# A change to a kernel

A Trainium2 kernel in raw Bass. Each change is traced through the code before it is run; then its result is given, and at the end why.

## The inputs

From the reference program:

~~~python
kernel_name = 'mk_vit_tower_d1_tok_img1024_r4_e47d9e'
~~~

The reference program's inputs, by name, type and shape:

~~~text
x: float32 [64, 3, 96, 96]
L0_tok_cls_token: float32 [1, 1, 256]
L0_tok_cls_pos_embedding: float32 [1, 1, 256]
L0_tok_ln1_g: float32 [768]
L0_tok_ln1_b: float32 [768]
L0_tok_W: float32 [768, 256]
L0_tok_bias: float32 [256]
L0_tok_ln2_g: float32 [256]
L0_tok_ln2_b: float32 [256]
L0_attn_Wqkv: float32 [256, 768]
L0_attn_bqkv: float32 [768]
L0_attn_Wout: float32 [256, 256]
L0_attn_bout: float32 [256]
L0_ffn_W1: float32 [1024, 256]
L0_ffn_b1: float32 [1024]
L0_ffn_W2: float32 [256, 1024]
L0_ffn_b2: float32 [256]
~~~

## The kernel

This version passes the check below. Parts that the changes do not touch are left out, as marked.

~~~python
from contextlib import ExitStack
from itertools import chain
import numpy as np
import concourse.bass as bass
from concourse import mybir
ALU = mybir.AluOpType
ACT = mybir.ActivationFunctionType
AX = mybir.AxisListType
F32 = mybir.dt.float32
BF16 = mybir.dt.bfloat16
B, CH, IMG, PS = 64, 3, 96, 16
HP = IMG // PS
TOK = HP * HP + 1
D = 256
NH, HD = 16, 16
F = 1024
PD = CH * PS * PS
KP = PD // 128
NT = B * TOK // 128
RL = B * TOK - 128 * NT
COLS = B * TOK
NP = B // 2
PW = 2 * TOK
K3 = 3 * TOK
SPAN = 64 + TOK
V3 = 3 * TOK
VW = HD + 1
HG = 6
LAG = 9
# ... lines 30 to 32 left out
NW = F * D
def head_order():
    return [4 * r + 2 * c + e for c in range(2) for r in range(4) for e in range(2)]
def shape_constants():
    token = np.minimum(128 * np.arange(NT + 1)[None, :] + np.arange(128)[:, None], B * TOK - 1)
    pos = (token % TOK).astype(np.float32)
    inv = (1.0 / np.float32(10000.0) ** (np.arange(0, HD, 2, dtype=np.float32) / np.float32(HD))).astype(np.float32)
    ang = pos[:, :, None] * np.concatenate([inv, inv])
    cos, sin = np.cos(ang), np.sin(ang)
    sin[:, :, :HD // 2] *= -1
    row = np.arange(128)
    vmask = (row[:, None] // TOK == np.arange(NH)[None, :] % 3)
    pmask = (row[:, None] // HD) % 2 == np.arange(2)[None, :]
# ... lines 46 to 50 left out
    for r in range(K3):
# ... lines 52 to 57 left out
FTAB = 128 + NH + 2 + 2 + 2 + TOK + D
NTAB = FTAB + 2 * (NT + 1) * HD
def live(t, n):
    return not isinstance(t, int) or 0 <= t < n
# ... lines 62 to 69 left out
def vit_block(nc, a, out):
    with ExitStack() as ctx:
# ... lines 72 to 75 left out
        tab = sb("tab", [128, NTAB])
        ident = tab[:, 0:128]
        vmask_o, pmask_o = 128, 128 + NH
        taken_o = pmask_o + 2
        patch_o, cls_o, hot_o, pe_o = taken_o + 2, taken_o + 3, taken_o + 4, taken_o + 4 + TOK
        cos_o, sin_o = FTAB, FTAB + (NT + 1) * HD
        w_in = sb("w_in", [128, KP, D])
        byp = sb("byp", [128, 2 * KP + 2])
        b1n, g1, b_v = byp[:, 0:KP], byp[:, KP:2 * KP], byp[:, 2 * KP:2 * KP + 2]
        wide = sb("wide", [128, 2 * D + F])
        g2, fb1, fb2 = wide[:, 0:D], wide[:, D:D + F], wide[:, D + F:2 * D + F]
        w_qk = sb("w_qk", [128, 2, 2 * D])
        w_v = sb("w_v", [128, 2, D])
        w_o = sb("w_o", [128, 2, D])
        w1t = sb("w1t", [128, 2, F], BF16)
        w2t = sb("w2t", [128, 8, D], BF16)
        pos_rows = sb("pos_rows", [K3, 5 * D], BF16)
        PE_ROWS, C_ROWS, QK_ROWS, O_ROWS = (0, D), (D, 2 * D), (2 * D, 4 * D), (4 * D, 5 * D)
        hot = sb("hot", [K3, COLS], BF16)
        onesf = sb("onesf", [128, 128])
        ones_c = sb("ones_c", [128, 1])
        nhalf = sb("nhalf", [128, 1])
# ... lines 98 to 106 left out
        hnT = sb("hnT", [128, 2, COLS])
# ... lines 108 to 124 left out
        w_raw, offs, brow, bhi, bres, bmid = carve(early, [
            ([KP, D], F32), ([7 * D], F32), ([2 * D], F32), ([5 * D], BF16), ([5 * D], F32), ([5 * D], BF16)])
        cls0, cls1, b2n, bfix, qko = (offs[0:K3, a * D:b * D] for a, b in ((0, 1), (1, 2), (2, 3), (3, 4), (4, 7)))
        pix = ximg[:, :, :].rearrange("p t n -> p (t n)")
        GPX = 6 * PD
        w1, w2 = carve(pix[:, 0:GPX], [([2, F], F32), ([8, D], F32)])
        *hd, n2T0, n2T1 = carve(pix[:, 0:GPX], 3 * [([F], F32)] + 2 * [([8, 128], BF16)])
        n2T = (n2T0, n2T1)
        later = carve(pix[:, GPX:NT * PD], 2 * [
            ([2, PW], F32), ([2, 2, PW], F32), ([NH], F32), ([NH * TOK], F32), ([HG, 128], F32), ([2, 2, V3], F32),
            ([2, NH * VW], F32), ([NH], F32), ([D], F32),
            ([2, 128], BF16), ([D], F32)])
# ... lines 137 to 143 stand in the diff
            "w_abs w_tot w_sc w_rc w_q w_done "
            "a_init a_stage s_ready s_max s_sub s_exp p_turned bank5 p5_evac p_evac v_evac v_turned v_block "
            "o_ready o_rec o_norm o_canvas "
            "m_set z_ready r_sum r_stat r_aggr r_var r_rstd r_nmr r_norm r_amax r_xs r_rc r_dsc r_rnd r_bias n_turned "
            "n_evac f_ready f_sum f_gelu f_amax f_xs f_rc f_dsc f_rnd f_turned f_evac e_ready e_out "
            "stored0 stored1"
        ).split()
        S = {n: sem(n) for n in names}
        ld_x = [sem(f"ld_x{t}") for t in range(NT + 1)]
        def cols(canvas, t, n):
            return canvas[:, :, bass.ds(128 * t, n)]
        def spread_row(v, n, parts=128):
            return bass.AP(v.tensor, v.offset, [[0, parts], [1, n]])
# ... lines 157 to 159 left out
        xT = two("xT", [128, KP, 128])
# ... lines 161 to 169 left out
        def rows(t):
            return RL if isinstance(t, int) and t == NT else 128
        def war(eng, s, t, behind=2):
            if not isinstance(t, int) or t >= behind:
                eng.wait_ge(S[s], t - behind + 1)
        def apart(eng, s, n):
            eng.wait_ge(s, n)
            eng.sem_inc(S["apart"], 1)
        ps_xT = bass.AP(ps, 0, [[4096, 128], [128, KP], [1, 128]])
        def ps_y(u):
# ... lines 180 to 186 stand in the diff
        ps_p5 = ps[:, 5, 0:SPAN]
        ps_aT = ps[:, 5, 128:128 + 2 * SPAN].rearrange("p (m c) -> p m c", m=2)
        ps_v = ps[:, 5, 352:352 + 2 * PW].rearrange("p (m c) -> p m c", m=2)
        ps_vT = ps[:, 6, :]
        ps_w = ps[:, 2, D:D + 2]
        ps_o = ps[:, 7, 0:NH * VW].rearrange("p (h c) -> p h c", c=VW)
        ps_z = ps[:, 0, 0:D]
        ps_nT = ps[:, 1, 0:D].rearrange("p (k c) -> p k c", k=2)
        ps_f = bass.AP(ps, 1024, [[4096, 128], [1, F]])
        ps_n2T = bass.AP(ps, 2048, [[4096, 128], [128, 8], [1, 128]])
        def ps_e(u):
            return ps[:, 6 + u, 0:D]
        A_FIRST, A_LAST = 6, NP
        block = ctx.enter_context(nc.Block())
        @block.sync
        def _(sp):
            def load_x(t):
                n = rows(t)
# ... lines 205 to 216 stand in the diff
            sp.wait_ge(S["x_norm"], 6)
            sp.dma_start(w1[:], a["W1"].rearrange("(k p) n -> p k n", p=128)).then_inc(S["ld_f1"], 16)
            sp.dma_start(w2[:], a["W2"].rearrange("(k p) n -> p k n", p=128)).then_inc(S["ld_f2"], 16)
            flat_out = out.rearrange("b t d -> (b t) d")
            for t in range(NT + 1):
                sp.wait_ge(S["e_out"], t + 1)
                n = rows(t)
                sp.dma_start(flat_out[128 * t:128 * t + n, :], ob[t % 2][0:n, :]).then_inc(S[f"stored{t % 2}"], 16)
            sp.wait_ge(S["stored0"], 16 * (NT // 2 + 1))
            sp.wait_ge(S["stored1"], 16 * (NT // 2))
# ... lines 227 to 233 stand in the diff
                                   start=(k == 0), stop=(k == KP - 1))
                mm.then_inc(S["crow"], 1)
            def add_rows(dst, t, which, only=False):
                a0, a1 = which
                return pe.matmul(dst, hot[:, bass.ds(128 * t, rows(t))], pos_rows[:, a0:a1], start=only, stop=True)
            def turn_pixels(t):
                pe.wait_ge(S["x_norm"], t + 1)
                war(pe, "x_evac", t, 1)
                n = rows(t)
                for k in range(KP):
                    mm = pe.transpose(ps_xT[:, k, 0:n], xn[t % 2][0:n, 128 * k:128 * k + 128], ident[0:n, 0:n])
                mm.then_inc(S["x_turned"], 1)
            def patch_product(t):
                pe.wait_ge(S["x_evac"], t + 1)
                war(pe, "y_mid", t)
                if t == 0:
                    pe.wait_ge(S["wg_done"], 2)
                n, dst = rows(t), ps_y(t % 2)
                for k in range(KP):
                    pe.matmul(dst[0:n, :], xT[t % 2][:, k, 0:n], w_in[:, k, :], start=(k == 0), stop=False)
# ... lines 254 to 261 stand in the diff
                add_rows(ps_pos[0:rows(t), :], t, PE_ROWS, only=True).then_inc(S["pos_ready"], 1)
            def turn_h(t):
                pe.wait_ge(S["h_norm"], t + 1)
                war(pe, "h_canvas", t, 1)
                n = rows(t)
                for k in range(2):
                    mm = pe.transpose(ps_hT[:, k, 0:n], hn[t % 2][0:n, 128 * k:128 * k + 128], ident[0:n, 0:n])
# ... lines 269 to 282 stand in the diff
                n = rows(t)
                for k in range(4):
                    mm = pe.transpose(ps_qkT[:, k, 0:n], qr[t % 2][0:n, 128 * k:128 * k + 128], ident[0:n, 0:n])
                mm.then_inc(S["qk_turned"], 1)
            def weight_total():
# ... lines 288 to 293 stand in the diff
                if live(s - LAG - 2, NT + 1):
                    turn_qk(s - LAG - 2)
                if live(s - 1, NT + 1):
                    if s == 15:
                        weight_total()
                    patch_product(s - 1)
                if live(s, NT + 1):
                    turn_pixels(s)
                if live(s - LAG, NT + 1):
# ... lines 303 to 321 stand in the diff
                war(pe, "s_sub", p, 1)
                for c in range(2):
                    for r in range(4):
                        for i in range(2):
                            lhs = qst[u][32 * r:32 * r + 32, c, TOK * i:TOK * i + TOK]
                            rhs = kst[u][32 * r:32 * r + 32, :, c, TOK * i:TOK * i + TOK]
                            o0 = 2 * TOK * c
                            dst = ps[64 * i:64 * i + TOK, r, o0:o0 + 2 * TOK].rearrange("p (e t) -> p e t", e=2)
                            mm = pe.matmul(dst, lhs, rhs, start=True, stop=True)
                mm.then_inc(S["s_ready"], 1)
            def values(p, u):
                for m in range(2):
                    for k in range(2):
                        mm = pe.matmul(ps_v[:, m, :], w_v[:, k, 128 * m:128 * m + 128],
                                       hnT[:, k, bass.ds(PW * p, PW)], start=(k == 0), stop=(k == 1))
                return mm
            def turn_probs(p, u):
                pe.wait_ge(S["s_exp"], p + 1)
                war(pe, "p_evac", p, 1)
# ... lines 341 to 345 left out
            def turn_values(p, u):
                pe.wait_ge(S["v_evac"], p + 1)
                war(pe, "v_block", p, 1)
# ... lines 349 to 353 left out
            def attend(p, u):
# ... lines 355 to 357 left out
                war(pe, "o_norm", p, 1)
                for g in range(HG):
                    n = 3 * VW if g < HG - 1 else VW
                    k = V3 if g < HG - 1 else TOK
                    for i in range(2):
                        mm = pe.matmul(ps[64 * i:64 * i + TOK, 7, 3 * VW * g:3 * VW * g + n],
# ... lines 364 to 372 left out
            def attention_step(s, u):
                if live(s, NP) and not (isinstance(s, int) and s == 0):
# ... lines 375 to 396 left out
            patch_step(NT + LAG + 1)
            patch_step(NT + LAG + 2)
            pe.wait_ge(S["ld_v"], 16)
            pe.wait_ge(S["qk_canvas"], NT + 1)
            steps(pe, attention_step, A_FIRST, A_LAST, NP + 1)
            pe.wait_ge(S["ld_o"], 16)
            pe.wait_ge(S["w_done"], 2)
            def out_product(t):
                pe.wait_ge(S["o_canvas"], min(NP, (128 * t + 127) // PW + 1))
                war(pe, "r_sum", t, 1)
# ... lines 407 to 409 left out
                add_rows(ps_z[0:n, :], t, O_ROWS).then_inc(S["z_ready"], 1)
            def turn_n(t):
                pe.wait_ge(S["r_rnd"], t + 1)
                war(pe, "n_evac", t, 1)
# ... lines 414 to 417 left out
            def up(t):
                pe.wait_ge(S["n_evac"], t + 1)
                war(pe, "f_sum", t, 1)
# ... lines 421 to 426 left out
            def turn_hidden(t):
                pe.wait_ge(S["f_rnd"], t + 1)
                war(pe, "f_evac", t, 1)
# ... lines 430 to 433 left out
            def down(t):
                pe.wait_ge(S["f_evac"], t + 1)
                war(pe, "e_out", t)
# ... lines 437 to 448 left out
                if live(s - 5, NT + 1):
                    turn_hidden(s - 5)
                if live(s - 3, NT + 1):
                    up(s - 3)
            attention_step(NP + 1, (NP + 1) % 2)
            ffn_step(0)
            attention_step(NP + 2, (NP + 2) % 2)
            for s in range(1, NT + 8):
# ... lines 457 to 467 stand in the diff
                v.wait_ge(ld_x[t], 16)
                n = rows(t)
                for j in range(2):
                    v.bn_stats(st[t % 2][0:n, j, :], ximg[0:n, t, PD // 2 * j:PD // 2 * (j + 1)]
                               ).then_inc(S["x_stat"], 1)
            def pixel_mean(t):
                v.wait_ge(S["x_stat"], 2 * t + 2)
                war(v, "x_nmr", t)
                n = rows(t)
                v.bn_aggr(mv[t % 2][0:n, 0, :], st[t % 2][0:n, 0:2, :]).then_inc(S["x_aggr"], 1)
            def pixel_var(t):
                v.wait_ge(S["x_aggr"], t + 1)
                war(v, "x_norm", t)
                n = rows(t)
                v.tensor_scalar(rs[t % 2][0:n, 0:1], mv[t % 2][0:n, 0, 1:2], EPS, None, ALU.add
                                ).then_inc(S["x_var"], 1)
# ... lines 484 to 491 left out
            def y_var(t):
                v.wait_ge(S["y_aggr"], t + 1)
                n = rows(t)
                v.tensor_scalar(rs[t % 2][0:n, 1:2], mv[t % 2][0:n, 1, 1:2], EPS, None, ALU.add
                                ).then_inc(S["y_var"], 1)
            def y_centre(t):
                n = rows(t)
                v.scalar_tensor_tensor(out=ymid[t % 2][0:n, :], in0=ps_y(t % 2)[0:n, :], scalar=mv[t % 2][0:n, 1, 0:1],
                                       in1=g2[0:n, :], op0=ALU.subtract, op1=ALU.mult).then_inc(S["y_mid"], 1)
            def h_first(t):
                v.wait_ge(S["y_rstd"], t + 1)
                v.wait_ge(S["y_mid"], t + 1)
                v.wait_ge(S["pos_ready"], t + 1)
                n = rows(t)
                v.scalar_tensor_tensor(out=h[0:n, t, :], in0=ymid[t % 2][0:n, :], scalar=rs[t % 2][0:n, 1:2],
                                       in1=ps_pos[0:n, :], op0=ALU.mult, op1=ALU.add).then_inc(S["h_ready"], 1)
# ... lines 508 to 511 left out
            def h_mean(t):
                v.wait_ge(S["h_stat"], t + 1)
                war(v, "h_norm", t)
                n = rows(t)
                v.bn_aggr(mv[t % 2][0:n, 2, :], st[t % 2][0:n, 3, :]).then_inc(S["h_aggr"], 1)
            def h_var(t):
                v.wait_ge(S["h_aggr"], t + 1)
                n = rows(t)
                v.tensor_scalar(rs[t % 2][0:n, 2:3], mv[t % 2][0:n, 2, 1:2], EPS, None, ALU.add
                                ).then_inc(S["h_var"], 1)
            def tcol(o):
                return tab[0:K3, o:o + 1]
            def leave_out(out, part, less, src):
# ... lines 525 to 578 stand in the diff
                v.wait_ge(S["w_sc"], 1)
                v.reciprocal(wrc[:, :], wsc[:, :]).then_inc(S["w_rc"], 1)
            def patch_step(s):
                if live(s - 3, NT + 1):
                    h_mean(s - 3)
                if live(s - LAG - 1, NT + 1):
                    rotate_cos(s - LAG - 1)
                if live(s - 3, NT + 1):
                    h_var(s - 3)
                if live(s - LAG - 1, NT + 1):
                    rotate_sin(s - LAG - 1)
                if live(s - 2, NT + 1):
                    y_stats(s - 2)
                if s == 16:
                    weight_scales()
                if live(s + 1, NT + 1):
                    pixel_stats(s + 1)
                if live(s - 2, NT + 1):
                    y_mean(s - 2)
                if live(s + 1, NT + 1):
                    pixel_mean(s + 1)
                if live(s - 2, NT + 1):
                    y_var(s - 2)
                if live(s + 1, NT + 1):
                    pixel_var(s + 1)
                if live(s - 2, NT + 1):
# ... lines 605 to 614 stand in the diff
                v.tensor_scalar(wf[:, :, :], wf[:, :, :], wrc[:, i:i + 1], MAGIC, ALU.mult, ALU.add
                                ).then_inc(S["w_q"], 1)
                yield
                v.wait_ge(S["w_q"], 2 * i + 1)
                v.tensor_scalar(wf[:, :, :], wf[:, :, :], -MAGIC, -1.0, ALU.add, ALU.max).then_inc(S["w_q"], 1)
                yield
                v.wait_ge(S["w_q"], 2 * i + 2)
                v.tensor_scalar(wt[:, :, :], wf[:, :, :], 1.0, None, ALU.min).then_inc(S["w_done"], 1)
                yield
            v.memset(ps[:, 0:4, :], 1.0)
            v.memset(ps[:, 7, :], 1.0)
            for u in range(2):
                v.tensor_copy(vbd[u][:, :, :].rearrange("p i (h c) -> p i h c", c=VW)[:, :, :, HD],
                              tab[:, vmask_o:vmask_o + NH].unsqueeze(1).to_broadcast([128, 2, NH])
                              ).then_inc(S["a_init"], 1)
            patch_step(NT + LAG + 1)
            def soften(p, u):
                v.wait_ge(S["s_ready"], p + 1)
                v.tensor_reduce(mx[u][:, :].rearrange("p (r h) -> p r h", r=4), ps_s, AX.X, ALU.max
                                ).then_inc(S["s_max"], 1)
                v.wait_ge(S["s_max"], p + 1)
                war(v, "p_turned", p)
# ... lines 637 to 639 left out
            def place_values(p, u):
                v.wait_ge(S["v_turned"], p + 1)
                war(v, "o_ready", p)
                m = tab[0:V3, vmask_o:vmask_o + NH]
                v.tensor_tensor(vbd[u][0:V3, :, :].rearrange("p i (h c) -> p i h c", c=VW)[:, :, :, 0:HD],
                                ps_vT[0:V3, :].rearrange("p (i h c) -> p i h c", i=2, c=HD),
                                bass.AP(m.tensor, m.offset, [[NTAB, V3], [0, 2], [1, NH], [0, HD]]), ALU.mult
                                ).then_inc(S["v_block"], 1)
            def normalise(p, u):
                v.wait_ge(S["o_ready"], p + 1)
                v.reciprocal(rec[u][:, :].unsqueeze(2), ps_o[:, :, HD:VW]).then_inc(S["o_rec"], 1)
                v.wait_ge(S["o_rec"], p + 1)
                if not isinstance(p, int) or p >= 2:
                    v.wait_ge(S["bank5"], p + 2)
                v.tensor_tensor(at[u][:, :].rearrange("p (h c) -> p h c", c=HD), ps_o[:, :, 0:HD],
                                rec[u][:, :].unsqueeze(2).to_broadcast([128, NH, HD]), ALU.mult
# ... lines 656 to 669 left out
            def residual(t):
                v.wait_ge(S["z_ready"], t + 1)
                n = rows(t)
                v.tensor_tensor(h[0:n, t, :], ps_z[0:n, :], h[0:n, t, :], ALU.add).then_inc(S["r_sum"], 1)
# ... lines 674 to 677 left out
            def token_mean(t):
                v.wait_ge(S["r_stat"], t + 1)
                war(v, "r_norm", t)
                n = rows(t)
                v.bn_aggr(mv[t % 2][0:n, 3, :], st[t % 2][0:n, 0, :]).then_inc(S["r_aggr"], 1)
            def token_var(t):
                v.wait_ge(S["r_aggr"], t + 1)
                n = rows(t)
                v.tensor_scalar(rs[t % 2][0:n, 3:4], mv[t % 2][0:n, 3, 1:2], EPS, None, ALU.add
# ... lines 687 to 691 left out
                                ).then_inc(S[f"{x}_amax"], 1)
            def step_size(x, c, t):
                v.wait_ge(S[f"{x}_amax"], t + 1)
                n = rows(t)
                v.tensor_scalar(sc[t % 8][0:n, c + 1:c + 2], sc[t % 8][0:n, c:c + 1], EPS, 1.0 / QB, ALU.max,
                                ALU.mult).then_inc(S[f"{x}_xs"], 1)
            def steps_per_unit(x, c, t):
                v.wait_ge(S[f"{x}_xs"], t + 1)
# ... lines 700 to 705 stand in the diff
                n = rows(t)
                v.scalar_tensor_tensor(out=hd[t % 3][0:n, :], in0=ps_f[0:n, :], scalar=sc[t % 8][0:n, 3:4],
                                       in1=fb1[0:n, :], op0=ALU.mult, op1=ALU.add).then_inc(S["f_sum"], 1)
            def finish(t):
                u = t % 2
                v.wait_ge(S["e_ready"], t + 1)
                v.wait_ge(S["r_bias"], t + 1)
                v.wait_ge(S["f_dsc"], t + 1)
# ... lines 714 to 716 left out
                v.scalar_tensor_tensor(out=ob[u][0:n, :], in0=ps_e(u)[0:n, :], scalar=sc[t % 8][0:n, 7:8],
                                       in1=h[0:n, t, :], op0=ALU.mult, op1=ALU.add).then_inc(S["e_out"], 1)
# ... lines 719 to 737 left out
                if live(s - 2, NT + 1):
                    largest("r", 0, hn[(s - 2) % 2], s - 2, "r_norm")
                if live(s, NT + 1):
                    residual(s)
                if live(s - 2, NT + 1):
                    step_size("r", 0, s - 2)
            for s in range(NT + 10):
                ffn_step(s)
# ... lines 746 to 756 stand in the diff
                act.wait_ge(S["x_nmr"], t + 1)
                war(act, "x_turned", t)
                n = rows(t)
                act.activation(xn[t % 2][0:n, :], ximg[0:n, t, :], ACT.Identity, bias=nmr[t % 2][0:n, 0:1],
                               scale=rs[t % 2][0:n, 0:1]).then_inc(S["x_norm"], 1)
            def pixels_out(t):
                act.wait_ge(S["x_turned"], t + 1)
                war(act, "y_ready", t)
                n = rows(t)
                act.activation(xT[t % 2][:, :, 0:n], ps_xT[:, :, 0:n], ACT.Copy).then_inc(S["x_evac"], 1)
            def h_normal(t):
                act.wait_ge(S["h_nmr"], t + 1)
                war(act, "h_turned", t)
# ... lines 770 to 772 left out
            def h_out(t):
                act.wait_ge(S["h_turned"], t + 1)
                to_canvas(hnT, ps_hT, t, "h_canvas")
            def to_canvas(canvas, src, t, done):
                n = rows(t)
                act.activation(cols(canvas, t, n), src[:, :, 0:n], ACT.Copy).then_inc(S[done], 1)
# ... lines 779 to 781 left out
            def patch_step(s):
                if live(s, NT + 1):
                    pixels_normal(s)
                if live(s - 4, NT + 1):
                    h_out(s - 4)
                if live(s - 3, NT + 1):
                    h_normal(s - 3)
                if live(s - LAG - 2, NT + 1):
                    qk_out(s - LAG - 2)
# ... lines 791 to 799 stand in the diff
            pixels_normal(1)
# ... lines 801 to 816 stand in the diff
                if s == 12:
                    act.wait_ge(S["ld_f2"], 16)
                    act.activation(w2t[:, :, :], w2[:, :, :], ACT.Abs, accum_out=wabs[:, 1:2]).then_inc(S["w_abs"], 1)
            def values_out(p, u):
                war(act, "v_turned", p)
                for m in range(2):
                    src = ps_v[:, m, :]
                    src = bass.AP(src.tensor, src.offset, [[4096, 128], [TOK, 2], [0, 3], [1, TOK]])
                    ins = act.activation(vds[u][:, m, :, :].rearrange("p i (r t) -> p i r t", r=3), src, ACT.Identity,
                                         bias=b_v[:, m:m + 1])
                ins.then_inc(S["v_evac"], 1)
            def last_probs_out(p, u):
                war(act, "o_ready", p)
                act.activation(pT[u][0:TOK, HG - 1, 0:SPAN], ps_p5[0:TOK, :], ACT.Copy).then_inc(S["p5_evac"], 1)
            def probs_out(p, u):
                act.wait_ge(S["p_turned"], p + 1)
                act.activation(pT[u][0:V3, 0:HG - 1, 0:SPAN], ps_pT[0:V3], ACT.Copy).then_inc(S["p_evac"], 1)
            def exponentials(p, u):
                act.wait_ge(S["s_sub"], p + 1)
                act.activation(pr[u][:, :], pr[u][:, :], ACT.Exp, scale=HD ** -0.5).then_inc(S["s_exp"], 1)
            def attended_out(p, u):
                dst = qkT[:, 0:2, bass.ds(PW * p, PW)].rearrange("p m (i t) -> p m i t", i=2)
                src = bass.AP(ps, 5 * 512 + 128, [[4096, 128], [SPAN, 2], [64, 2], [1, TOK]])
                act.activation(dst, src, ACT.Copy).then_inc(S["o_canvas"], 1)
# ... lines 841 to 860 left out
            def n_out(t):
                act.wait_ge(S["n_turned"], t + 1)
                war(act, "f_ready", t)
# ... lines 864 to 875 left out
            def hidden_out(t):
                act.wait_ge(S["f_turned"], t + 1)
                war(act, "e_ready", t)
# ... lines 879 to 885 left out
                    gelu(s - 2)
                if live(s - 1, NT + 1):
                    n_out(s - 1)
                if live(s, NT + 1):
                    tokens_rounded(s)
                if live(s - 3, NT + 1):
                    hidden_out(s - 3)
            for s in range(NT + 4):
# ... lines 894 to 900 stand in the diff
                pool.tensor_tensor(rs[u][0:n, i:i + 1], rs[u][0:n, i:i + 1], nhalf[0:n, :], ALU.pow
                                   ).then_inc(S[done], 1)
            def add_rotated(t):
                u = t % 2
                pool.wait_ge(S["qk_rot"], t + 1)
                war(pool, "qk_turned", t)
                n = rows(t)
                pool.tensor_tensor(qr[u][0:n, :], qa[u][0:n, :], qb[u][0:n, :], ALU.add).then_inc(S["qk_sum"], 1)
            def shift(i, c, t, ready, done):
                pool.wait_ge(S[ready], t + 1)
                n = rows(t)
                pool.tensor_scalar(nmr[t % 2][0:n, i:i + 1], mv[t % 2][0:n, c, 0:1], rs[t % 2][0:n, c:c + 1], -1.0,
                                   ALU.mult, ALU.mult).then_inc(S[done], 1)
            def patch_step(s):
                if live(s - 3, NT + 1):
                    inverse_root(2, s - 3, (s - 3) % 2, "h_var", "h_rstd")
                    shift(1, 2, s - 3, "h_rstd", "h_nmr")
                if live(s - LAG - 1, NT + 1):
                    add_rotated(s - LAG - 1)
                if live(s - 2, NT + 1):
                    inverse_root(1, s - 2, s % 2, "y_var", "y_rstd")
                if live(s + 1, NT + 1):
                    inverse_root(0, s + 1, (s + 1) % 2, "x_var", "x_rstd")
                    shift(0, 0, s + 1, "x_rstd", "x_nmr")
            def hot_columns(b0, b1):
                pool.tensor_scalar(hot[:, TOK * b0:TOK * b1].rearrange("p (b t) -> p b t", t=TOK),
                                   bass.AP(tab, hot_o, [[NTAB, K3], [0, b1 - b0], [1, TOK]]), 1.0, None, ALU.mult
                                   ).then_inc(S["hot_done"], 1)
            for t in range(2):
                inverse_root(0, t, t, "x_var", "x_rstd")
                shift(0, 0, t, "x_rstd", "x_nmr")
            pool.wait_ge(S["ld_tab"], 16)
# ... lines 933 to 940 stand in the diff
                    pool.wait_ge(S["x_norm"], NT)
                    pool.wait_ge(S["qk_canvas"], 2)
                war(pool, "s_ready", p)
                pool.tensor_tensor(qst[u][:, :, :], qkT[:, 0:2, bass.ds(PW * p, PW)],
                                   bass.AP(ones_c, 0, [[1, 128], [0, 2], [0, PW]]), ALU.mult)
                kc = qkT[:, 2:4, bass.ds(PW * p, PW)]
                m = tab[:, pmask_o:pmask_o + 2]
                for e in range(2):
                    ins = pool.tensor_tensor(kst[u][:, e, :, :], kc,
                                             bass.AP(m.tensor, m.offset + e, [[NTAB, 128], [0, 2], [0, PW]]), ALU.mult)
# ... lines 951 to 956 left out
            patch_step(NT + LAG + 1)
            pool.wait_ge(S["qk_canvas"], NT + 1)
            steps(pool, stage_step, A_FIRST, A_LAST, NP, begin=2)
            pool.wait_ge(S["ld_wide"], 16)
            def add_down_offset(t):
                pool.wait_ge(S["r_norm"], t + 1)
                n = rows(t)
                pool.tensor_tensor(h[0:n, t, :], h[0:n, t, :], fb2[0:n, :], ALU.add).then_inc(S["r_bias"], 1)
            def token_shift(t):
                pool.wait_ge(S["r_rstd"], t + 1)
                war(pool, "r_norm", t)
                n = rows(t)
                pool.tensor_scalar(nms[t % 2][0:n, :], mv[t % 2][0:n, 3, 0:1], rs[t % 2][0:n, 3:4], -1.0,
                                   ALU.mult, ALU.mult).then_inc(S["r_nmr"], 1)
            def tokens_normal(t):
                pool.wait_ge(S["r_nmr"], t + 1)
                war(pool, "n_turned", t)
                n = rows(t)
                pool.tensor_scalar(hn[t % 2][0:n, :], h[0:n, t, :], rs[t % 2][0:n, 3:4], nms[t % 2][0:n, :],
                                   ALU.mult, ALU.add).then_inc(S["r_norm"], 1)
            def rescale(x, c, i, t):
                pool.wait_ge(S[f"{x}_xs"], t + 1)
                n = rows(t)
                pool.tensor_scalar(sc[t % 8][0:n, c + 3:c + 4], sc[t % 8][0:n, c + 1:c + 2], wsc[0:n, i:i + 1], 1.0,
                                   ALU.mult, ALU.mult).then_inc(S[f"{x}_dsc"], 1)
# ... lines 982 to 996 left out
_IN = (("x", (B * TOK, PD)), ("table", (128, NTAB)), ("W", (PD, D)),
       ("by_partition", (128, 2 * KP + 2)), ("offsets", (7 * D,)), ("rows", (2 * D + F,)),
       ("Wqk", (D, 2 * D)), ("Wv", (D, D)), ("Wo", (D, D)), ("W1", (D, F)), ("W2", (F, D)))
def kernel(x, L0_tok_cls_token, L0_tok_cls_pos_embedding, L0_tok_ln1_g, L0_tok_ln1_b, L0_tok_W, L0_tok_bias,
# ... lines 1001 to 1007 left out
    def qk_columns(v):
        v = np.asarray(v)
        lead = v.shape[:-1]
        heads = v.reshape(lead + (3, NH, HD))[..., 0:2, :, :]
        return heads[..., head_order(), :].reshape(lead + (2 * D,))
    x = np.asarray(x)
    patches = np.zeros((B, TOK, PD), x.dtype)
    patches[:, 1:] = x.reshape(B, CH, HP, PS, HP, PS).transpose(0, 2, 4, 3, 5, 1).reshape(B, TOK - 1, PD)
    wqkv, bqkv = np.asarray(L0_attn_Wqkv), np.asarray(L0_attn_bqkv)
    arrays = {
        "x": patches.reshape(B * TOK, PD), "table": shape_constants(), "W": L0_tok_W,
        "by_partition": np.concatenate([by_partition(L0_tok_ln1_b), by_partition(L0_tok_ln1_g),
                                        by_partition(bqkv[2 * D:])], 1),
        "offsets": np.concatenate([np.asarray(v).reshape(-1) for v in (
# ... lines 1022 to 1031 left out
    out = nc.dram_tensor("out", (B, TOK, D), _mybir.dt.float32, kind="ExternalOutput").ap()
# ... lines 1033 to 1035 left out
~~~

## The check

Each version is built for the chip and then run in the instruction-level simulator with its race detector on. The run must end, and the outputs must be finite and agree with the reference within bounds. A version can fail by a data race, a semaphore race, a deadlock, NaN or inf, wrong values, a read of memory that it has not written, or a refusal by the build. The simulator fills memory that was never written with NaN and refuses most reads of bytes that still belong to an earlier tile.

## Change 1, to the kernel above

~~~diff
--- before.py
+++ after.py
@@ -137,7 +137,7 @@
         qst, kst, mx, pr, pT, vds, vbd, rec, at, nT, ob = zip(later[:11], later[11:])
         ps = ctx.enter_context(nc.psum_tensor("ps", [128, 8, 512], F32))
         names = (
-            "apart ld_tab ld_rot ld_w ld_byp ld_offs ld_wide ld_qk ld_v ld_o ld_f1 ld_f2 "
+            "apart ld_tab ld_pe ld_rot ld_w0 ld_w1 ld_byp ld_offs ld_rows ld_g2 ld_wide ld_qk ld_v ld_o ld_f1 ld_f2 "
             "cset crow bmix b_hi b_res b_mid b_done wg_done hot_done "
             "x_stat x_aggr x_var x_rstd x_nmr x_norm x_turned x_evac y_ready pos_ready y_stat y_aggr y_var y_rstd y_mid h_ready "
             "h_stat h_aggr h_var h_rstd h_nmr h_norm h_turned h_canvas qk_ready qk_rot qk_sum qk_turned qk_canvas "
@@ -180,7 +180,10 @@
             return ps[:, (2, 7)[u], 0:D]
         ps_pos = ps[:, 3, 0:D]
         ps_hT = ps[:, 4, 0:D].rearrange("p (k c) -> p k c", k=2)
-        ps_qk = ps[:, 5, :]
+        def qk_bank(t):
+            return 7 if t > NT - LAG + 1 and t % 2 else 5
+        def ps_qk(t):
+            return ps[:, qk_bank(t), :]
         ps_qkT = ps[:, 6, :].rearrange("p (k c) -> p k c", k=4)
         ps_s = bass.AP(ps, 0, [[4096, 128], [512, 4], [TOK, 4], [1, TOK]])
         ps_pT = ps[:, 4, 0:5 * SPAN].rearrange("p (g c) -> p g c", c=SPAN)
@@ -205,12 +208,13 @@
                 sp.dma_start(ximg[0:n, t, :], a["x"][128 * t:128 * t + n, :]).then_inc(ld_x[t], 16)
             w_rows = a["W"].rearrange("(k p) n -> p k n", p=128)
             load_x(0)
-            sp.dma_start(w_raw[:, 0:3, :], w_rows[:, 0:3, :]).then_inc(S["ld_w"], 16)
+            sp.dma_start(w_raw[:, 0:3, :], w_rows[:, 0:3, :]).then_inc(S["ld_w0"], 16)
             load_x(1)
-            sp.dma_start(offs[0:48, :], spread_row(a["offsets"], 7 * D, 48)).then_inc(S["ld_offs"], 16)
             load_x(2)
+            sp.dma_start(offs[:, 4 * D:7 * D], spread_row(a["offsets"][4 * D:7 * D], 3 * D, 128)).then_inc(S["ld_rows"], 16)
+            load_x(3)
             sp.dma_start(w_qk[:], a["Wqk"].rearrange("(k p) n -> p k n", p=128)).then_inc(S["ld_qk"], 16)
-            for t in range(3, NT + 1):
+            for t in range(4, NT + 1):
                 load_x(t)
             sp.dma_start(w_v[:], a["Wv"].rearrange("(k p) n -> p k n", p=128)).then_inc(S["ld_v"], 16)
             sp.dma_start(w_o[:], a["Wo"].rearrange("(k p) n -> p k n", p=128)).then_inc(S["ld_o"], 16)
@@ -227,7 +231,8 @@
         @block.tensor
         def _(pe):
             def patch_offset():
-                pe.wait_ge(S["ld_w"], 32)
+                pe.wait_ge(S["ld_w0"], 16)
+                pe.wait_ge(S["ld_w1"], 16)
                 pe.wait_ge(S["ld_byp"], 16)
                 for k in range(KP):
                     mm = pe.matmul(ps[0:K3, 6, 0:D], bass.AP(byp, k, [[2 * KP + 2, 128], [0, K3]]), w_raw[:, k, :],
@@ -254,8 +259,8 @@
                 if t >= 2:
                     product_offset(t)
             def product_offset(t):
-                if t == 2:
-                    pe.wait_ge(S["hot_done"], 2)
+                if isinstance(t, int) and t >= 2:
+                    pe.wait_ge(S["hot_done"], min(t, 16))
                 add_rows(ps_y(t % 2)[0:rows(t), :], t, C_ROWS).then_inc(S["y_ready"], 1)
             def position_rows(t):
                 war(pe, "h_ready", t, 1)
@@ -269,14 +274,17 @@
                 mm.then_inc(S["h_turned"], 1)
             def qk_product(t):
                 pe.wait_ge(S["h_canvas"], t + 1)
-                war(pe, "qk_rot", t, 1)
+                late = t > NT - LAG + 1
+                war(pe, "qk_rot", t, 2 if late else 1)
                 if t == 0:
                     pe.wait_ge(S["ld_qk"], 16)
                     pe.wait_ge(S["b_done"], 2)
-                n = rows(t)
+                if qk_bank(t) == 7:
+                    pe.wait_ge(S["y_mid"], NT)
+                n, dst = rows(t), ps_qk(t)
                 for k in range(2):
-                    pe.matmul(ps_qk[0:n, :], hnT[:, k, 128 * t:128 * t + n], w_qk[:, k, :], start=(k == 0), stop=False)
-                add_rows(ps_qk[0:n, :], t, QK_ROWS).then_inc(S["qk_ready"], 1)
+                    pe.matmul(dst[0:n, :], hnT[:, k, 128 * t:128 * t + n], w_qk[:, k, :], start=(k == 0), stop=False)
+                add_rows(dst[0:n, :], t, QK_ROWS).then_inc(S["qk_ready"], 1)
             def turn_qk(t):
                 pe.wait_ge(S["qk_sum"], t + 1)
                 war(pe, "qk_canvas", t, 1)
@@ -288,6 +296,11 @@
                 pe.wait_ge(S["w_abs"], 2)
                 pe.wait_ge(S["y_mid"], 13)
                 pe.matmul(ps_w, onesf[:, :], wabs[:, :], start=True, stop=True).then_inc(S["w_tot"], 1)
+            def early_step(s):
+                turn_pixels(s)
+                patch_product(s - 1)
+                position_rows(s - 2)
+                turn_h(s - 3)
             def patch_step(s):
                 if live(s - 2, NT + 1):
                     position_rows(s - 2)
@@ -303,19 +316,24 @@
                     qk_product(s - LAG)
                 if live(s - 3, NT + 1):
                     turn_h(s - 3)
+            pe.wait_ge(S["cset"], 1)
+            for i in range(14):
+                pe.matmul(ps[:, 7, 0:128], onesf[:, :], onesf[:, :], start=True, stop=True)
             pe.wait_ge(S["ld_tab"], 16)
             turn_pixels(0)
             patch_offset()
             patch_product(0)
             turn_pixels(1)
             patch_product(1)
+            turn_pixels(2)
             pe.wait_ge(S["hot_done"], 1)
             pe.wait_ge(S["b_done"], 1)
             product_offset(0)
             product_offset(1)
             position_rows(0)
-            turn_pixels(2)
-            for s in range(3, NT + LAG + 1):
+            for s in range(3, LAG):
+                early_step(s)
+            for s in range(LAG, NT + LAG + 1):
                 patch_step(s)
             def scores(p, u):
                 pe.wait_ge(S["a_stage"], p + 1)
@@ -457,11 +475,11 @@
                 ffn_step(s)
         @block.vector
         def _(v):
-            v.memset(onesf[:, :], 1.0)
+            v.memset(onesf[:, :], 1.0).then_inc(S["cset"], 1)
+            v.memset(nhalf[:, :], -0.5).then_inc(S["cset"], 1)
             v.memset(ones_c[:, :], 1.0)
             v.memset(less_magic[:, :], -MAGIC)
             v.memset(magic[:, :], MAGIC).then_inc(S["m_set"], 1)
-            v.memset(nhalf[:, :], -0.5).then_inc(S["cset"], 1)
             def htile(t):
                 return h[:, :, :].rearrange("p t d -> p (t d)")[:, bass.ds(D * t, D)]
             def pixel_stats(t):
@@ -525,54 +543,56 @@
                 return v.scalar_tensor_tensor(out=out, in0=part, scalar=tcol(taken_o + less), in1=src,
                                               op0=ALU.mult, op1=ALU.add)
             qo, py = slice(2 * D, 5 * D), slice(0, 2 * D)
-            for t in range(2):
-                pixel_stats(t)
-                pixel_mean(t)
-                pixel_var(t)
-            v.wait_ge(S["ld_w"], 32)
+            pixel_stats(0)
+            pixel_mean(0)
+            pixel_var(0)
+            v.wait_ge(S["ld_w0"], 16)
             v.wait_ge(S["ld_byp"], 16)
-            for k in range(3, KP):
+            for k in range(3):
                 ins = v.tensor_scalar(w_in[:, k, :], w_raw[:, k, :], g1[:, k:k + 1], None, ALU.mult)
             ins.then_inc(S["wg_done"], 1)
-            pixel_stats(2)
+            pixel_stats(1)
+            pixel_mean(1)
+            pixel_var(1)
             v.wait_ge(S["ld_tab"], 16)
-            v.wait_ge(S["ld_offs"], 32)
+            v.wait_ge(S["ld_pe"], 16)
+            v.wait_ge(S["ld_offs"], 16)
+            v.wait_ge(S["crow"], 1)
+            v.tensor_tensor(bfix, ps[0:K3, 6, 0:D], bfix, ALU.add).then_inc(S["bmix"], 1)
             v.tensor_tensor(cls0, cls0, cls1, ALU.add).then_inc(S["bmix"], 1)
             v.scalar_tensor_tensor(out=b2n, in0=b2n, scalar=tcol(patch_o), in1=tab[0:K3, pe_o:pe_o + D],
                                    op0=ALU.mult, op1=ALU.add).then_inc(S["bmix"], 1)
-            v.wait_ge(S["bmix"], 2)
+            v.wait_ge(S["bmix"], 1)
+            v.tensor_scalar(brow[0:K3, D:2 * D], bfix, tcol(patch_o), None, ALU.mult).then_inc(S["bmix"], 1)
+            v.wait_ge(S["bmix"], 3)
             v.scalar_tensor_tensor(out=brow[0:K3, 0:D], in0=cls0, scalar=tcol(cls_o), in1=b2n,
                                    op0=ALU.mult, op1=ALU.add).then_inc(S["bmix"], 1)
-            v.wait_ge(S["crow"], 1)
-            v.tensor_tensor(bfix, ps[0:K3, 6, 0:D], bfix, ALU.add).then_inc(S["bmix"], 1)
-            v.wait_ge(S["bmix"], 4)
-            v.tensor_scalar(brow[0:K3, D:2 * D], bfix, tcol(patch_o), None, ALU.mult).then_inc(S["bmix"], 1)
+            pixel_stats(2)
             pixel_mean(2)
             pixel_var(2)
             v.wait_ge(S["b_hi"], 1)
             leave_out(bres[0:K3, py], bhi[0:K3, py], 0, brow[0:K3, :]).then_inc(S["b_res"], 1)
             v.wait_ge(S["b_mid"], 1)
             leave_out(pos_rows[:, py], bmid[0:K3, py], 1, bres[0:K3, py]).then_inc(S["b_done"], 1)
-            v.wait_ge(S["b_hi"], 2)
-            leave_out(bres[0:K3, qo], bhi[0:K3, qo], 0, qko).then_inc(S["b_res"], 1)
             nh = 2 * NH
             def rotate_cos(t):
                 u = t % 2
                 v.wait_ge(S["qk_ready"], t + 1)
                 war(v, "qk_sum", t)
                 n = rows(t)
+                if t == 0:
+                    v.wait_ge(S["ld_rot"], 16)
                 cosb = bass.AP(tab, cos_o + HD * t, [[NTAB, n], [0, nh], [1, HD]])
                 v.tensor_tensor(qa[u][0:n, :].rearrange("p (h d) -> p h d", d=HD),
-                                ps_qk[0:n, :].rearrange("p (h d) -> p h d", d=HD), cosb, ALU.mult)
+                                ps_qk(t)[0:n, :].rearrange("p (h d) -> p h d", d=HD), cosb, ALU.mult)
             def rotate_sin(t):
                 u = t % 2
                 n = rows(t)
                 sinb = bass.AP(tab, sin_o + HD * t, [[NTAB, n], [0, nh], [HD // 2, 2], [1, HD // 2]])
-                turned = bass.AP(ps, 5 * 512 + 1, [[4096, n], [HD, nh], [-1, 2], [2, HD // 2]])
+                turned = bass.AP(ps, qk_bank(t) * 512 + 1, [[4096, n], [HD, nh], [-1, 2], [2, HD // 2]])
                 v.tensor_tensor(qb[u][0:n, :].rearrange("p (h a i) -> p h a i", a=2, i=HD // 2), turned, sinb,
                                 ALU.mult).then_inc(S["qk_rot"], 1)
-            v.wait_ge(S["ld_wide"], 16)
-            v.wait_ge(S["ld_rot"], 16)
+            v.wait_ge(S["ld_g2"], 16)
             def weight_scales():
                 v.wait_ge(S["w_tot"], 1)
                 v.tensor_scalar(wsc[:, :], ps_w, 1.0 / NW, EPS, ALU.mult, ALU.max).then_inc(S["w_sc"], 1)
@@ -605,10 +625,14 @@
                     y_centre(s - 2)
                     h_first(s - 2)
                     h_stats(s - 2)
-            patch_step(2)
-            v.wait_ge(S["b_mid"], 2)
-            leave_out(pos_rows[:, qo], bmid[0:K3, qo], 1, bres[0:K3, qo]).then_inc(S["b_done"], 1)
-            for s in range(3, NT + LAG + 1):
+            for s in range(2, NT + LAG + 1):
+                patch_step(s)
+                if s == 4:
+                    v.wait_ge(S["b_hi"], 2)
+                    leave_out(bres[0:K3, qo], bhi[0:K3, qo], 0, qko).then_inc(S["b_res"], 1)
+                if s == 6:
+                    v.wait_ge(S["b_mid"], 2)
+                    leave_out(pos_rows[:, qo], bmid[0:K3, qo], 1, bres[0:K3, qo]).then_inc(S["b_done"], 1)
                 patch_step(s)
             def ternary(i, wf, wt):
                 v.wait_ge(S["w_rc"], 1)
@@ -700,6 +724,8 @@
                 n = rows(t)
                 v.reciprocal(sc[t % 8][0:n, c + 2:c + 3], sc[t % 8][0:n, c + 1:c + 2]).then_inc(S[f"{x}_rc"], 1)
             def hidden_sum(t):
+                if t == 0:
+                    v.wait_ge(S["ld_wide"], 16)
                 v.wait_ge(S["f_ready"], t + 1)
                 v.wait_ge(S["r_dsc"], t + 1)
                 war(v, "f_turned", t, 3)
@@ -746,11 +772,13 @@
         @block.scalar
         def _(act):
             act.dma_start(byp[:], a["by_partition"]).then_inc(S["ld_byp"], 16)
-            act.dma_start(tab[:, 0:FTAB], a["table"][:, 0:FTAB]).then_inc(S["ld_tab"], 16)
-            act.dma_start(w_raw[:, 3:6, :], a["W"].rearrange("(k p) n -> p k n", p=128)[:, 3:6, :]).then_inc(S["ld_w"], 16)
-            act.dma_start(offs[48:112, :], spread_row(a["offsets"], 7 * D, 64)).then_inc(S["ld_offs"], 16)
-            act.dma_start(wide[:, :], spread_row(a["rows"], 2 * D + F)).then_inc(S["ld_wide"], 16)
+            act.dma_start(tab[:, 0:pe_o], a["table"][:, 0:pe_o]).then_inc(S["ld_tab"], 16)
+            act.dma_start(w_raw[:, 3:6, :], a["W"].rearrange("(k p) n -> p k n", p=128)[:, 3:6, :]).then_inc(S["ld_w1"], 16)
+            act.dma_start(tab[:, pe_o:FTAB], a["table"][:, pe_o:FTAB]).then_inc(S["ld_pe"], 16)
+            act.dma_start(offs[0:K3, 0:4 * D], spread_row(a["offsets"][0:4 * D], 4 * D, K3)).then_inc(S["ld_offs"], 16)
+            act.dma_start(wide[:, 0:D], spread_row(a["rows"][0:D], D)).then_inc(S["ld_g2"], 16)
             act.dma_start(tab[:, FTAB:NTAB], a["table"][:, FTAB:NTAB]).then_inc(S["ld_rot"], 16)
+            act.dma_start(wide[:, D:2 * D + F], spread_row(a["rows"][D:2 * D + F], D + F)).then_inc(S["ld_wide"], 16)
             act.preload_act_table(ACT.Exp)
             def pixels_normal(t):
                 act.wait_ge(ld_x[t], 16)
@@ -791,9 +819,9 @@
                 if live(s, NT + 1):
                     pixels_out(s)
             pixels_normal(0)
-            act.wait_ge(S["ld_w"], 32)
+            act.wait_ge(S["ld_w1"], 16)
             act.wait_ge(S["ld_byp"], 16)
-            for k in range(3):
+            for k in range(3, KP):
                 ins = act.activation(w_in[:, k, :], w_raw[:, k, :], ACT.Copy, scale=g1[:, k:k + 1])
             ins.then_inc(S["wg_done"], 1)
             pixels_out(0)
@@ -801,16 +829,19 @@
             qo, py = slice(2 * D, 5 * D), slice(0, 2 * D)
             act.wait_ge(S["bmix"], 5)
             act.activation(bhi[0:K3, py], brow[0:K3, :], ACT.Copy).then_inc(S["b_hi"], 1)
+            pixels_out(1)
             act.wait_ge(S["b_res"], 1)
             act.activation(bmid[0:K3, py], bres[0:K3, py], ACT.Copy).then_inc(S["b_mid"], 1)
-            pixels_out(1)
-            act.activation(bhi[0:K3, qo], qko, ACT.Copy).then_inc(S["b_hi"], 1)
             pixels_normal(2)
-            act.wait_ge(S["b_res"], 2)
-            act.activation(bmid[0:K3, qo], bres[0:K3, qo], ACT.Copy).then_inc(S["b_mid"], 1)
             pixels_out(2)
             for s in range(3, NT + LAG + 3):
                 patch_step(s)
+                if s == 3:
+                    act.wait_ge(S["ld_rows"], 16)
+                    act.activation(bhi[0:K3, qo], qko, ACT.Copy).then_inc(S["b_hi"], 1)
+                if s == 5:
+                    act.wait_ge(S["b_res"], 2)
+                    act.activation(bmid[0:K3, qo], bres[0:K3, qo], ACT.Copy).then_inc(S["b_mid"], 1)
                 if s == 10:
                     act.wait_ge(S["ld_f1"], 16)
                     act.activation(w1t[:, :, :], w1[:, :, :], ACT.Abs, accum_out=wabs[:, 0:1]).then_inc(S["w_abs"], 1)
@@ -894,7 +925,7 @@
                 ffn_step(s)
         @block.gpsimd
         def _(pool):
-            pool.wait_ge(S["cset"], 1)
+            pool.wait_ge(S["cset"], 2)
             def inverse_root(i, t, u, ready, done):
                 pool.wait_ge(S[ready], t + 1)
                 n = rows(t)
@@ -933,8 +964,9 @@
             hot_columns(0, 7)
             inverse_root(0, 2, 0, "x_var", "x_rstd")
             shift(0, 0, 2, "x_rstd", "x_nmr")
-            hot_columns(7, B)
             for s in range(2, NT + LAG + 1):
+                if s <= 16:
+                    hot_columns(4 * s - 1, min(B, 4 * s + 3))
                 patch_step(s)
             def stage_pair(p, u):
                 if isinstance(p, int) and p < 2:
~~~

### Trace

1. The diff in order.
 - Names: adds `ld_pe ld_w0 ld_w1 ld_rows ld_g2`, drops `ld_w`.
 - `ps_qk(t)`: bank 5, or bank 7 for odd t > NT-LAG+1.
 - Sync: `ld_w0`; `offs[:, 4D:7D]` under `ld_rows`; tile 3 is loaded earlier.
 - PE: split weight waits, `hot_done` counts, the late `qk_rot` distance, `early_step`, 14 warm-up matmuls into bank 7.
 - Vector: `cset` counts, setup order, `bmix` order, `ld_g2`/`ld_rot`/`ld_wide` waits, and the main loop body.
 - Scalar: loads split, weight slices 3 to 5, rounding of the qo rows moved to s=3 and s=5.
 - Pool: `cset` 2, and `hot_columns` cut into 4-batch pieces.

2. Constants: TOK=37, B=64, COLS=2368, NT=18, RL=64, LAG=9, KP=6.

3. Weights. `w_raw[:, 0:3]` comes under `ld_w0` and `3:6` under `ld_w1`. Vector scales slices 0 to 2 after `ld_w0`, and scalar scales 3 to 5 after `ld_w1`. PE reads all six after both semaphores. Each wait is for 16 on its own semaphore, so the full increment means the data landed. `wg_done` reaches 2 from one increment on each engine, and `patch_product(0)` waits for 2. Closed.

4. Table and offsets. `ident`, the masks, `taken_o` and `patch_o`, `cls_o`, `hot_o` must lie in the printed load ranges. `hot_o = taken_o + 4` and `pe_o = hot_o + TOK`, so `tab[:, 0:pe_o]` holds them all, and pool waits `ld_tab`. `pe_o:FTAB` has D columns, read by `b2n` after `ld_pe`. The offsets cls0, cls1, b2n, bfix are columns 0 to 4D, rows 0:K3, covered by `ld_offs`=16. qko is columns 4D:7D, covered by `ld_rows`, which scalar waits for before it writes bhi. Vector's read of qko follows `b_hi`>=2, which comes after that wait. Closed.

5. Does the new `bmix` order still satisfy its waits? The increments are: bfix 1, cls0 2, b2n 3. The wait for 1 precedes brow[D:2D] (increment 4), and the wait for 3 precedes brow[0:D] (increment 5). All come from vector in order. Scalar waits for 5. Closed.

6. Warm-up. PE waits `cset`>=1, which the onesf memset raises. It writes bank 7 columns 0:128; the later `patch_product(1)` on bank 7 is also PE and begins with start=True. No other engine uses bank 7 that early. Pool needs nhalf and waits `cset`>=2, the second increment. Closed.

7. hot. `hot_columns(0, 7)` gives count 1 and 259 columns. Loop s=2 gives batches 7 to 11, count 2; s=16 gives 63 to 64, count 16. Count t covers 37(4t+3) columns: t=2 gives 407 against 384 needed, t=15 gives 2331 against 2048, and t=16 onwards has all 2368. `position_rows(0)` follows `hot_done`>=1, and `position_rows(1)` needs 256 of 259. Later position rows come after `product_offset` of the same tile on PE. Closed.

8. Bank 7 for qk: t = 11, 13, 15, 17. `pe.wait_ge(S["y_mid"], NT)` asks for 18, which means that `y_centre(17)` has read bank 7, provided each `y_centre` increments once. The distance of 2 on `qk_rot` matches alternation of 5 and 7 from t=11: t=11 waits 10, t=12 waits 11, covering t=10 in bank 5. This rests on single increments, so the vector loop decides it.

9. The vector loop. The added lines are `for s in range(2, NT + LAG + 1):` and `patch_step(s)`, then the two `if` blocks. The old `patch_step(s)` line stays as context after them, at loop indentation. The hunk header says 10 lines become 14: three context, eight added, three context, which confirms it. So each iteration calls `patch_step(s)` twice.

10. Could a repeated call be harmless? Trip s=2, first call: `y_stats(0)`, `pixel_stats(3)`, `y_mean(0)`, `pixel_mean(3)`, `y_var(0)`, `pixel_var(3)`, then the y tail with `y_centre(0)`, `h_first(0)`, `h_stats(0)`. `x_var` goes from 3 to 4 and `y_mid` from 0 to 1. The second call repeats them all, with `x_var` 5 and `y_mid` 2.

11. Is the second call ordered against its consumers? Its waits are for the same counts, all already met. `pixel_mean(3)` waits `x_stat`>=8 and `x_nmr`>=2; `pixel_var(3)` waits `x_aggr`>=4 and `x_norm`>=2. Meanwhile pool at s=2 passes `x_var`>=4 on the first call's increment and runs `inverse_root(0, 3, ...)`, which reads and writes `rs[1][:, 0:1]`, then `shift`, which reads `mv[1][:, 0, 0:1]`. The second `pixel_mean(3)` writes `mv[1][:, 0]` and the second `pixel_var(3)` writes `rs[1][:, 0:1]`. No wait of either engine orders those: vector would need `x_nmr`>=4, and it asks only for 2.

12. The same on PSUM: after the first `y_centre(0)`, `y_mid`=1 frees PE's `patch_product(2)`, whose `war` asks for 1, to write `ps_y(0)`, bank 2. The second call's `y_centre(0)` still reads bank 2. Nothing holds PE back. The Trainium skill's PSUM page says that a TensorE write and a VectorE read in one bank and quadrant at once are a collision and must be guarded by semaphore.

13. Would a deadlock come before that? The second call's waits are non-decreasing thresholds already passed, so vector does not block there; extra increments only release others early. By s=10 `y_mid` is near double the true count, so step 8's guard also opens early. Wrong values would follow too, but the unordered accesses occur already at s=2.

14. Scalar's moves: `b_hi` 2 after step 3, needed by vector in its s=4 block; `b_res` 2 then releases the s=5 block, and `b_mid` 2 vector's s=6 block. PE needs `b_done` 2 only at s=9. No cycle appears among these.

15. Weighing: the loads, counts and bank split hold by themselves. The doubled `patch_step(s)` leaves writes of `mv`, `rs` and reads of bank 2 unordered against pool and PE on every schedule. The race detector should report a data race first, ahead of any numeric comparison.

Verdict before the run: it fails with a data race (chance of passing: 2 in 100).

### Result

The version failed with a data race.

~~~text
RaceCondition: Single-core race (core 0)
READ(st0) without proper synchronization with prior op WRITE(st0) which is DVE instruction #38, but this READ is only synchronized with DVE instructions through #36.
Prior Instruction I-2060 : DVE BNStats wait:S[y_ready]>=1 out=[dt.float32@st0_set+12:[[24, 128], [1, 6]]] in=[dt.float32@ps_set+1024:[[4096, 128], [1, 256]]]  update:S[y_stat]++1
Current Instruction I-2065 : DVE BNStatsAggregate wait:S[y_stat]>=1 out=[dt.float32@mv0_set+2:[[8, 128], [1, 2]]] in=[dt.float32@st0_set+12:[[24, 128], [1, 6]]]  update:S[y_aggr]++1
~~~

## Trying a fix

Steps 9 and 10 found this doubled `patch_step(s)`. I-2060 is the second `y_stats(0)` at s=2, writing `st0` as DVE #38; I-2065 is the following `y_mean(0)`, whose `y_stat`>=1 the first call already met, so its read is ordered only through #36.

~~~diff
--- before.py
+++ after.py
@@ -634,5 +634,4 @@
                     v.wait_ge(S["b_mid"], 2)
                     leave_out(pos_rows[:, qo], bmid[0:K3, qo], 1, bres[0:K3, qo]).then_inc(S["b_done"], 1)
-                patch_step(s)
             def ternary(i, wf, wt):
                 v.wait_ge(S["w_rc"], 1)
~~~

One call per trip makes `y_stat`, `x_var`, `y_mid` and the rest count tiles again. The kept call precedes the s=4 and s=6 blocks; scalar supplies `b_hi` 2 after its step 3 and `b_mid` 2 after its step 5, and PE needs `b_done` 2 only at s=9, so no cycle appears. The remaining risk is a second fault hidden by the first, most likely in the reuse of the `early` buffers or bank 7, or in a left-out line. Chance of passing: 90 in 100.

The patched version failed with a data race.

~~~text
RaceCondition: Single-core race (core 0)
WRITE(ps) without proper synchronization with prior op READ(ps) which is DVE instruction #282, but this WRITE is only synchronized with DVE instructions through #279.
Prior Instruction I-2598 : DVE TensorTensor wait:S[qk_sum]>=16 out=[dt.float32@qa1_set:[[512, 128], [1, 512]]] in=[dt.float32@ps_set+3584:[[4096, 128], [1, 512]], dt.float32@tab_set+715:[[1051, 128], [0, 32], [1, 16]]] op=AluOpType.mult 
Current Instruction I-2601 : DVE Memset out=[dt.float32@ps_set+3584:[[4096, 128], [1, 512]]] mode=Const constant=1065353216 
~~~

### A second try, on top of the first

The first fault is gone; another, which it hid, now shows. I-2598 is `rotate_cos(17)`: it waits `qk_sum`>=16, writes `qa1` and reads `tab` column 443 + 16*17 = 715 and ps offset 3584 = 7*512, bank 7. I-2601 is `v.memset(ps[:, 7, :], 1.0)`, which the vector engine reaches after s=27. It is synchronized only through DVE #279, and the read is #282. Before the change tile 17 lay in bank 5; `qk_bank` and `ps_qk(t)` moved it to bank 7 without a guard at this memset. The repair must order both reads of tile 17 ahead of the write. `rotate_sin(17)` follows `rotate_cos(17)` and raises `qk_rot` to 18 = NT, so a wait for NT just before the memset suffices. `rotate_sin(18)` comes later and uses bank 5. The memset of banks 0 to 3 touches no qk tile.

~~~diff
--- before.py
+++ after.py
@@ -646,4 +646,5 @@
                 yield
             v.memset(ps[:, 0:4, :], 1.0)
+            v.wait_ge(S["qk_rot"], NT)
             v.memset(ps[:, 7, :], 1.0)
             for u in range(2):
~~~

The wait asks for 18 increments of `qk_rot`, all from `rotate_sin(0)` to `rotate_sin(17)`, issued earlier on the same engine, so it orders both bank 7 reads and cannot deadlock. A wait for NT + 1 would block, since tile 18 is rotated afterwards. PE's switch to bank 7 is guarded by `y_mid` and `qk_rot`. What remains is a fault later in the attention or feed-forward part, where the left-out lines likely keep their old guards. Chance of passing: 88 in 100.

The patched version passed the check.

The pass confirms that one `patch_step(s)` per trip and the `qk_rot` wait together satisfy the check; it does not confirm any chip result, since the patched version was not run on a chip. The patch cures both reported faults. It keeps the bank 7 split and gives up any overlap of `rotate_sin(17)` with the bank 7 memset. The same wait could stand before the memset of banks 0 to 3.

## Why change 1 failed

The rule comes from the messages, which give no credit for program order: for these Vector instructions, a conflicting access counts as ordered only through a wait or an explicit drain that proves the earlier one finished, even on the same engine. Before the change each trip made one call, so each absolute threshold belonged to a fresh increment. The bank 7 memset had no qk read before it, because the earlier kernel kept qk in bank 5.

A chip would be harmed by the doubled call (not run). The second `y_var(0)` overwrites pool's root with variance plus EPS, and the second `h_first(0)`, whose `y_rstd` wait is met, uses it. PE may also write bank 2 while vector rereads it, a collision by the Trainium skill's PSUM page. For the bank 7 memset only the simulator's report stands here; harm on a chip is not shown.

The trace in hindsight. Step 9 decided it, with steps 10 and 11: two calls per trip, and waits already met. The steps named vector against pool and vector against PE; the first message names vector against vector, from the same doubled call. Those two pairs were never reported by a run.

Step 15 is false: "The loads, counts and bank split hold by themselves". The bank split lacked an ordering between vector's reads of tile 17 in bank 7 and its memset of that bank, as the second run showed. Step 8 covered only the PE side. Steps 11 and 13 speak of all the waits of the second call, though the bodies of `y_stats`, `y_mean` and `h_stats` stand in left-out lines; the first message prints the first two of those waits.

To carry over. When a diff adds a call at the top of a loop body, check whether the old call still stands as context below, since repeated absolute waits are already met. When a buffer moves to another PSUM bank, check every other access to that bank, by the same engine too, memsets included.
